# A change to a kernel

A Trainium2 kernel in raw Bass. Each change is traced through the code before it is run; then its result is given, and at the end why.

## The inputs

From the reference program:

~~~python
kernel_name = 'mk_gnn_preln_d2_gnn_r32_714f70'
~~~

The reference program's inputs, by name, type and shape:

~~~text
x: float32 [3125, 128]
src: int32 [53125]
dst: int32 [53125]
L0_gnn_W_in: float32 [128, 128]
L0_gnn_b_in: float32 [128]
L0_gnn_W1: float32 [128, 256]
L0_gnn_b1: float32 [256]
L0_gnn_W2: float32 [256, 128]
L0_gnn_b2: float32 [128]
L0_gnn_clearance: float32 [1]
L1_gnn_W1: float32 [128, 128]
L1_gnn_b1: float32 [128]
L1_gnn_W2: float32 [128, 128]
L1_gnn_b2: float32 [128]
~~~

## The kernel

This version passes the check below. Parts that the changes do not touch are left out, as marked.

~~~python
from contextlib import ExitStack
import concourse.bass as bass
from concourse import mybir
F32 = mybir.dt.float32
F16 = mybir.dt.float16
I32 = mybir.dt.int32
ALU = mybir.AluOpType
ACT = mybir.ActivationFunctionType
AX = mybir.AxisListType
NODES = 3125
P = 128
FULL = NODES // P
LAST = NODES - FULL * P
TILES = FULL + 1
SHORT = TILES - 1
STACK = 64
EDGES = 53125
FEAT = 128
HID = 256
STEPS = 12
DT = 0.5
EPS = 1e-5
GROUP_TILES = 4
GROUPS = [(0, 4), (4, 4), (8, 4), (12, 4), (16, 4), (21, 4), (20, 1)]
NG = len(GROUPS)
TAIL = NG - 1
SPANS = [(k0 * P, min(nt * P, NODES - k0 * P)) for k0, nt in GROUPS]
K_ORDER = [(k, g) for g, (k0, nt) in enumerate(GROUPS[:TAIL]) for k in range(k0, k0 + nt) if k != SHORT]
K_ORDER += [(SHORT, TAIL - 1), (GROUPS[TAIL][0], TAIL)]
HEAD = 2 * GROUP_TILES
LAST_HEAD = GROUP_TILES
WIN = 5
WINDOWS = NODES // WIN
WQ = 125
WCOLS = WINDOWS // WQ
WROW = TILES * WIN
SLOTS = 128
CHUNK = EDGES // WQ
BANK_WIN = 4
BANKS = 3
BATCH = BANKS * BANK_WIN
BATCHES = WINDOWS // BATCH
RUN = 2
EVERY = 4
TURN_AT = [2 + EVERY * g for g in range(NG)]
PROD_AT = [b + EVERY // 2 for b in TURN_AT]
LO_AT = [b + 4 for b in PROD_AT]
ENTRY_BATCHES = (LO_AT[-1] + 2) // 2 * 2
PACK = 4096
LANES = 32
BLOCK = NODES // 5
HALVES = [(0, 313), (313, BLOCK - 313)]
SUB = 5
TURNS = CHUNK // SUB
OPEN = 1
SCRATCH = TILES * FEAT + 512 + 128 + 1024 + 256 + 512
SPLIT_TOP = 14
LN_SCALE = 2.0**11
ROW_BOUND = 12.0
def gnn_kernel(nc, x, src, dst, W_in, b_in, W1, b1, W2, b2, clearance, G1, gb1, G2, gb2, out):
    ctx = ExitStack()
    with ctx:
        def sb(name, shape, dt):
            return ctx.enter_context(nc.sbuf_tensor(name, shape, dt))
        def sem(name):
            return ctx.enter_context(nc.semaphore(name))
        rdeg_dram = nc.dram_tensor("rdeg_scratch", (NODES,), F32).ap()
        dinv_dram = nc.dram_tensor("dinv_scratch", (NODES,), F32).ap()
        deg_dram = nc.dram_tensor("deg_scratch", (NODES,), F32).ap()
        packed_dram = nc.dram_tensor("packed_scratch", (EDGES,), I32).ap()
        x2_dram = nc.dram_tensor("x2_scratch", (NODES, FEAT), F32).ap()
        rest_dram = nc.dram_tensor("rest_scratch", (TILES, P, NODES), F16).ap()
# ... lines 73 to 76 left out
        lo = sb("lo", [P, TILES, FEAT], F16)
        w_in = sb("w_in", [FEAT, FEAT], F32)
        w1 = sb("w1", [FEAT, HID], F32)
        w2 = sb("w2", [FEAT, 2, FEAT], F32)
        wg = sb("wg", [FEAT, 2, FEAT], F32)
        bias = sb("bias", [P, 4, FEAT], F32)
        b1c = sb("b1c", [FEAT, 2], F32)
        ident = sb("ident", [P, P], F32)
        rest_tile = sb("rest_tile", [P, GROUP_TILES * P], F16)
        cols = sb("cols", [128, 300], F32)
        flag = sb("flag", [1, 1], I32)
        scratch = sb("scratch", [128, SCRATCH], F32)
        at = [0]
        def col(n):
            at[0] += n
            return cols[:, at[0] - n:at[0]]
        decay = col(1)
        keep = col(1)
        now_keep = col(1)
        first_scale = col(1)
        deg_sum = col(1)
        ones_col = col(1)
# ... lines 99 to 112 left out
        root = col(TILES)
        dinv = col(TILES)
        assert at[0] <= 300
        spare = cols[:, at[0] - 4 * TILES:at[0]]
        stats2 = spare[:, 0:12 * 6].rearrange("p (k s) -> p k s", s=6)
        guess = spare[:, 12 * 6:12 * 6 + TILES]
        row = scratch[:, 0:NODES]
        xload = scratch[:, 0:TILES * FEAT].rearrange("p (k f) -> p k f", f=FEAT)
        o = TILES * FEAT
        agg = [scratch[:, o:o + 512], scratch[:, o + 512:o + 640]]
        o += 640
        hid = [scratch[:, o:o + 1024].rearrange("p (h n) -> p h n", h=2),
               scratch[:, o + 1024:o + 1280].rearrange("p (h n) -> p h n", h=2)]
        squares = scratch[:, o:o + 2 * FEAT].rearrange("p (i f) -> p i f", i=2)
        ones_all = scratch[:, o + 2 * FEAT:o + 3 * FEAT]
        o += 1280
        act_out = scratch[:, o:o + 512]
        stats = scratch[:, o:o + TILES * 6].rearrange("p (k s) -> p k s", s=6)
        ones_row = scratch[0:1, o - 256:o - 128]
        assert o + 512 == SCRATCH
        half = scratch[:, :].bitcast(F16)
        nl, nr = 128 * BATCH, WROW * BATCH
        count_l = half[:, 0:128 * RUN].rearrange("p (i w) -> p i w", w=RUN)
        o = 128 * RUN
        count_r = half[:, o:o + WROW * RUN].rearrange("p (i w) -> p i w", w=RUN)
        o += WROW * RUN
        Lb, Rb = [], []
        for _ in range(2):
            Lb.append(half[:, o:o + nl].rearrange("p (b i w) -> p b i w", b=BATCH // RUN, w=RUN))
            Rb.append(half[:, o + nl:o + nl + nr].rearrange("p (b i w) -> p b i w", b=BATCH // RUN, w=RUN))
            o += nl + nr
        key_l = half[:, o:o + WINDOWS]
        key_r = half[:, o + 626:o + 626 + WINDOWS]
        o += 1252
        assert o <= SCRATCH * 2
        late = adj_flat[:, 0:(TILES - 1) * NODES].bitcast(F32).rearrange("p (r c) -> p r c", c=NODES)
        yT = [late[:, 4 * i:4 * i + 4, 1302:1302 + P] for i in range(2)]
        o = 0
        e_dst = scratch[0:WQ, o:o + CHUNK]
        e_src = scratch[0:WQ, o + CHUNK:o + 2 * CHUNK]
        o += 2 * CHUNK
        e_sk = scratch[0:WQ, o:o + CHUNK]
        e_raw = scratch[0:WQ, o + CHUNK:o + 2 * CHUNK]
        o += 2 * CHUNK
        h = 2 * o
        c625 = half[0:WQ, h:h + BLOCK]
        h += BLOCK + 1
        gL = half[0:WQ, h:h + SUB * 128].rearrange("p (c i) -> p c i", c=SUB)
        h += SUB * 128
        gR = half[0:WQ, h:h + SUB * BLOCK].rearrange("p (c i) -> p c i", c=SUB)
        h += SUB * BLOCK + 1
        g_one = half[0:WQ, h:h + 128]
        g_zero = half[0:WQ, h + 128:h + 256]
        h += 256
        g_rest = half[:, h:h + BLOCK]
        h += BLOCK + 1
        g_deg = scratch[0:1, h // 2:h // 2 + BLOCK]
        assert h // 2 + BLOCK <= SCRATCH
        room = adj_flat[0:WQ, :].bitcast(F32)
        roomi = adj_flat[0:WQ, :].bitcast(I32)
        o = [0]
        def place(n, like=room):
            o[0] += n
            return like[:, o[0] - n:o[0]]
        e_in_d = place(CHUNK + 1, roomi)
        e_in_s = place(CHUNK, roomi)
# ... lines 179 to 195 left out
        lane_i = place(WINDOWS, talli)
        row_i = place(WINDOWS, talli)
        ones16 = place(1, tall).bitcast(F16)
        o[0] += o[0] % 2
        steps16 = place((WIN + 1) * (WINDOWS + 1) // 2, tall).bitcast(F16)[:, 0:(WIN + 1) * WINDOWS].rearrange(
            "p (d q) -> p d q", d=WIN + 1)
        assert o[0] <= TILES * NODES // 2
        ps = ctx.enter_context(nc.psum_tensor("ps", [128, 8, 512], F32))
        ps_agg = [ps[:, 0, :], ps[:, 1, :], ps[:, 2, :]]
        ps_hid = [ps[:, 3, :], ps[:, 4, :]]
        ps_hid_tail = [ps[:, 7, 0:P], ps[:, 7, P:2 * P]]
        ps_out = [ps[:, 5, :], ps[:, 6, :]]
        s_x = [sem(f"x_loaded{g}") for g in range(NG)]
        s_w = sem("weights_loaded")
        s_dst = sem("destinations_loaded")
        s_src = sem("sources_loaded")
        s_decay = sem("clearance_loaded")
        s_b_in = sem("entry_weights_loaded")
        s_const = sem("search_constants_made")
        s_ident = sem("identity_made")
        s_counts = sem("one_hot_counts_made")
        s_here = sem("chunk_choices_ready")
        s_packed = sem("packed_edges_ready")
        s_packed_out = sem("packed_edges_stored")
        s_chunk = sem("chunk_rows_ready")
        s_start = sem("window_starts_ready")
        s_wedges = [sem(f"window_edges_loaded{g}") for g in range(WCOLS)]
        s_keys = sem("window_edges_based")
        s_keysT = sem("window_edges_transposed")
        s_edge = sem("slot_edges_ready")
        s_bits = sem("slot_fields_ready")
        s_steps = sem("destination_steps_ready")
        s_counted = sem("destination_steps_summed")
        s_ln = sem("norm_factors_ready")
        s_deg = sem("degrees_counted")
        s_degsum = sem("degrees_summed")
        s_flag = sem("flag_ready")
# ... lines 233 to 241 left out
        s_yTc = sem("entry_columns_copied")
        s_e = sem("entry_products_ready")
        s_v = sem("vector_chain")
        s_kc = sem("window_keys_copied")
# ... lines 246 to 299 left out
        def rows(t, dram, g):
            k0, nt = GROUPS[g]
            k1 = min(k0 + nt, FULL)
            pairs = [(t[:, k0:k1, :], dram[k0 * P:k1 * P, :].rearrange("(k p) f -> p k f", p=P))]
            if k0 + nt == TILES:
                pairs.append((t[0:LAST, SHORT, :], dram[FULL * P:NODES, :]))
            return pairs
        def parts(g):
            return 2 if sum(GROUPS[g]) == TILES else 1
        def tiles_of(t, g):
            k0, nt = GROUPS[g]
            return t[:, k0:k0 + nt, :].rearrange("p k f -> p (k f)")
        def window_layout(a):
            return a.rearrange("(g q d) -> q g d", g=WCOLS, q=WQ)
        @block.sync
        def _(sp):
# ... lines 316 to 336 left out
            with sp.If(missed != 0):
# ... lines 338 to 349 left out
                sp.wait_ge(g_degs, 16 * (5 + OPEN))
                sp.dma_start(rest_dram[SHORT, STACK:P, :], rest_dram[SHORT, 0:STACK, :]).then_inc(g_pair, 16)
                sp.dma_start(deg[0:WQ, :].rearrange("p (g d) -> p g d", g=WCOLS), window_layout(deg_dram)
                             ).then_inc(g_degl, 16)
# ... lines 354 to 360 left out
            sp.wait_ge(s_last[2], 1)
            sp.dma_start(adj[STACK:P, SHORT, :], adj[0:STACK, SHORT, :]).then_inc(s_pair, 16)
            sp.dma_start(row, rdeg_dram.rearrange("(a n) -> a n", a=1).broadcast_to((128, NODES))
                         ).then_inc(s_norms_in, 16)
            with nc.allow_non_contiguous_dma("a column of one float per node"):
# ... lines 366 to 369 left out
            for g in range(NG + 2):
# ... lines 371 to 374 left out
                if g >= 2:
# ... lines 376 to 378 left out
                    for sbuf, dram in rows(state, x2_dram, b):
                        sp.dma_start(dram, sbuf).then_inc(s_x2o[b], 16)
                    sp.dma_start(row[:, c0:c0 + n], dinv_dram[c0:c0 + n].rearrange("(a n) -> a n", a=1).broadcast_to((128, n))
                                 ).then_inc(s_dinv[b], 16)
            for g in range(NG):
                sp.wait_ge(c_lo[1], g + 1)
                for sbuf, dram in rows(state, x2_dram, g):
                    sp.dma_start(sbuf, dram).then_inc(s_x2i[g], 16)
            for g in range(NG):
                sp.wait_ge(c_use[1], g + 1)
                for sbuf, dram in rows(state, out, g):
                    sp.dma_start(dram, sbuf).then_inc(s_res, 16)
            sp.wait_ge(s_res, 16 * (NG + 1))
        @block.gpsimd
        def _(pool):
            big = dict(allow_small_or_imprecise_dtypes=True)
            nc.gpsimd.memset(e_in_d[:, CHUNK:CHUNK + 1], 1 << 20)
            nc.gpsimd.memset(state[:, SHORT, :], 0.0).then_inc(s_pad, 1)
            nc.gpsimd.iota(thresholds, pattern=[[WIN, WINDOWS]], base=0, channel_multiplier=0, **big)
            nc.gpsimd.iota(chunk_d[:, CHUNK + 1:CHUNK + 2], pattern=[[0, 1]], base=0, channel_multiplier=CHUNK, **big)
            nc.gpsimd.iota(wfirst, pattern=[[WQ * WIN, WCOLS]], base=0, channel_multiplier=WIN, **big).then_inc(s_const, 1)
            nc.gpsimd.memset(ident[:, :], 0.0).then_inc(s_ident, 1)
            pool.wait_ge(s_ident, 1)
            nc.gpsimd.memset(ones16, 1.0)
            nc.gpsimd.memset(ones_col, 1.0)
            nc.gpsimd.memset(ones_row, 1.0)
            nc.gpsimd.affine_select(out=ident[:, :], in_=ident[:, :], compare_op=ALU.not_equal, fill=1.0,
                                    base=0, pattern=[[-1, P]], channel_multiplier=1).then_inc(s_ident, 1)
            nc.gpsimd.memset(lo[:, SHORT, :], 0.0)
            nc.gpsimd.memset(dinv_col[:, SHORT:TILES], 0.0)
            nc.gpsimd.iota(count_l, pattern=[[1, 128], [0, RUN]], base=0, channel_multiplier=0, **big)
            nc.gpsimd.iota(count_r.rearrange("p (k d) w -> p k d w", d=WIN), pattern=[[1, TILES], [LANES, WIN], [0, RUN]],
                           base=1, channel_multiplier=0, **big).then_inc(s_counts, 1)
            pool.wait_ge(s_packed_out, 32)
            for g in range(WCOLS):
                pool.wait_ge(s_start, g + 1)
                nc.gpsimd.indirect_dma_start(
                    wedge_i[:, g, :], None, packed_dram.rearrange("(n o) -> n o", o=1),
                    bass.IndirectOffsetOnAxis(ap=start_i[:, g:g + 1], axis=0)).then_inc(s_wedges[g], 16)
            pool.wait_ge(s_ln, 1)
            for g, (k0, nt) in enumerate(GROUPS):
                for k in range(k0, k0 + nt):
                    last = nc.gpsimd.tensor_scalar(state[:, k, :], state[:, k, :], ln_a[:, k:k + 1], ln_b[:, k:k + 1],
                                                   ALU.mult, ALU.add)
                last.then_inc(s_y, 1)
            pool.wait_ge(s_flag, 1)
            missed = pool.value_load(flag[0:1, 0:1], min_val=0, max_val=1)
            with pool.If(missed != 0):
                pool.wait_ge(s_last[2], 1)
                nc.gpsimd.iota(c625, pattern=[[1, BLOCK]], base=0, channel_multiplier=0, **big).then_inc(g_count, 1)
                pool.wait_ge(g_pair, 16)
                def stream_rest(turn, g):
                    c0, n = SPANS[g]
                    with pool.Fori(0, TILES) as k:
                        pool.wait_ge(s_restu, (turn * NG + g) * TILES + k + OPEN)
                        pool.dma_start(rest_tile[:, 0:n],
                                       rest_dram[bass.ds(k, 1), :, c0:c0 + n].rearrange("k p d -> p (k d)")
                                       ).then_inc(s_rest[g], 16)
                with pool.Fori(0, STEPS + 2) as t:
                    for g in range(NG):
                        stream_rest(t, g)
        @block.tensor
        def _(pe):
            for done in (*s_mm, g_done, s_restu, s_hid, s_out):
                pe.sem_inc(done, OPEN)
            pe.wait_ge(s_here, 1)
            for g in range(WCOLS):
                nc.tensor.matmul(ps[0:WQ, g, 0:CHUNK + 2], here[:, g * WQ:(g + 1) * WQ], chunk_d, start=True, stop=True
                                 ).then_inc(s_chunk, 1)
            pe.wait_ge(s_ident, 2)
            for g in range(WCOLS):
                pe.wait_ge(s_keys, g + 1)
                nc.tensor.transpose(ps[:, g, 0:WQ], wedge[:, g, :], ident[0:WQ, 0:WQ]).then_inc(s_keysT, 1)
            pe.wait_ge(s_steps, 1)
            for g in range(WCOLS):
                for d in range(WIN + 1):
                    mm = nc.tensor.matmul(ps[0:WQ, 6, g * (WIN + 1) + d:g * (WIN + 1) + d + 1],
                                          steps16[:, d, g * WQ:(g + 1) * WQ], ones16[:, 0:1], start=True, stop=True)
            mm.then_inc(s_counted, 1)
            def degree_total():
                pe.wait_ge(s_deg, 1)
                nc.tensor.matmul(ps[0:1, 6, 64:65], deg_sum[0:WQ, :], ones_col[0:WQ, :], start=True, stop=True
                                 ).then_inc(s_degsum, 1)
            def entry_transpose(g):
                k0, nt = GROUPS[g]
                pe.wait_ge(s_y, g + 1)
                if g == 0:
                    pe.wait_ge(s_flag, 1)
                else:
                    pe.wait_ge(s_yTc, g)
                for i in range(nt):
                    mm = nc.tensor.transpose(ps[:, 6, i * P:(i + 1) * P], state[:, k0 + i, :], ident[:, :])
                mm.then_inc(s_yT, 1)
            def entry_product(g):
                k0, nt = GROUPS[g]
                pe.wait_ge(s_b_in, 32)
                pe.wait_ge(s_yTc, g + 1)
                if g >= 1:
                    pe.wait_ge(s_upd, g)
                nc.tensor.matmul(ps[:, 7, 0:nt * FEAT], ones_row, bias[0:1, 0:1, :].broadcast_to((1, nt, FEAT)),
                                 start=True, stop=False)
                for i in range(nt):
                    mm = nc.tensor.matmul(ps[:, 7, i * FEAT:(i + 1) * FEAT], yT[g % 2][:, i, :], w_in[:, :],
                                          start=False, stop=(i == nt - 1))
                mm.then_inc(s_e, 1)
            def window(buf, w, bank, place):
                b, i_ = w // RUN, w % RUN
                target = bank[:, 0:BANK_WIN * WROW].rearrange("p (k c) -> p k c", k=TILES)
                return nc.tensor.matmul(target[:, :, place * WIN:(place + 1) * WIN], Lb[buf][:, b, :, i_],
                                        Rb[buf][:, b, :, i_].rearrange("p (k d) -> p k d", d=WIN),
                                        start=True, stop=True)
            def multiply(u, i):
                pe.wait_ge(s_lr[u], i + 1)
                pe.wait_ge(s_ev[u], i + OPEN)
                for w in range(BATCH):
                    mm = window(u, w, ps[:, 3 * u + w // BANK_WIN, :], w % BANK_WIN)
                mm.then_inc(s_mm[u], 1)
            for b in range(ENTRY_BATCHES):
                multiply(b % 2, b // 2)
                if b == 1:
                    degree_total()
                if b in TURN_AT:
                    entry_transpose(TURN_AT.index(b))
                if b in PROD_AT:
                    entry_product(PROD_AT.index(b))
            with pe.Fori(ENTRY_BATCHES // 2, BATCHES // 2) as i:
                for u in range(2):
                    multiply(u, i)
            pe.wait_ge(s_last[0], 1)
            window(0, 0, ps[:, 6, :], 0).then_inc(s_last[1], 1)
            missed = pe.value_load(flag[0:1, 0:1], min_val=0, max_val=1)
            with pe.If(missed != 0):
                pe.wait_ge(s_last[2], 1)
                pe.wait_ge(g_conv, 1)
                def tile_sum(j, number, left):
                    first = (j * (TILES + 1) + number) * TURNS
                    pe.wait_ge(g_ready, first + 1)
                    for b, (c0, n) in enumerate(HALVES):
                        nc.tensor.matmul(ps[:, b, 0:n], g_zero, c625[:, c0:c0 + n], start=True, stop=False)
                    with pe.Fori(0, TURNS) as c:
                        pe.wait_ge(g_ready, first + c + 1)
                        for s in range(SUB):
                            for b, (c0, n) in enumerate(HALVES):
                                mm = nc.tensor.matmul(ps[:, b, 0:n], left(s), gR[:, s, c0:c0 + n],
                                                      start=False, stop=False)
                        mm.then_inc(g_done, 1)
                    for b, (c0, n) in enumerate(HALVES):
                        mm = nc.tensor.matmul(ps[:, b, 0:n], g_zero, c625[:, c0:c0 + n], start=False, stop=True)
                    mm.then_inc(g_tile, 1)
                with pe.Fori(0, 5) as j:
                    with pe.Fori(0, TILES) as k:
# ... lines 530 to 534 left out
                pe.wait_ge(g_degk, 5 + OPEN)
            def edge_sums(turn, g, split, first, part=(0, TILES)):
                c0, n = SPANS[g]
                bank = ps_agg[2 if g == TAIL else g % 2][:, 0:n]
                his, los = split
                def product(values, k, is_first, is_last):
                    return nc.tensor.matmul(bank, values[:, k, :], adj[:, k, c0:c0 + n], start=is_first, stop=is_last)
                for at in range(*part):
                    k, owner = K_ORDER[at]
                    if g == 0 and owner == 0:
                        if at == 0:
                            pe.wait_ge(his, first + 1)
                            for i in range(GROUP_TILES):
                                product(hi, K_ORDER[i][0], i == 0, False)
                            pe.wait_ge(los, first + 1)
                            for i in range(GROUP_TILES):
                                mm = product(lo, K_ORDER[i][0], False, False)
                        continue
                    if g == 0:
# ... lines 554 to 556 left out
                    if k == K_ORDER[-1][0]:
                        with pe.If(missed != 0):
                            with pe.Fori(0, TILES) as r:
                                pe.wait_ge(s_rest[g], (turn * TILES + r + 1) * 16)
                                nc.tensor.matmul(bank, hi[:, bass.ds(r, 1), :].rearrange("p k f -> p (k f)"),
                                                 rest_tile[:, 0:n], start=False, stop=False)
                                nc.tensor.matmul(bank, lo[:, bass.ds(r, 1), :].rearrange("p k f -> p (k f)"),
                                                 rest_tile[:, 0:n], start=False, stop=False).then_inc(s_restu, 1)
                    product(hi, k, at == 0, False)
                    if k != SHORT:
                        mm = product(lo, k, False, k == K_ORDER[-1][0])
                return mm
            pe.wait_ge(s_last[2], 1)
            pe.wait_ge(s_w, 16 * 8)
            def step(t, last):
                def hidden(g):
                    n = SPANS[g][1]
                    pe.wait_ge(s_aggT, t * NG + g + 1 + OPEN)
                    pe.wait_ge(s_gelu, t * 2 * NG + (2 * g if g < TAIL else 0) + OPEN)
                    for h in range(2):
                        nc.tensor.matmul(ps_hid_tail[h] if g == TAIL else ps_hid[h][:, 0:n], w1[:, h * FEAT:(h + 1) * FEAT],
                                         agg[g == TAIL][:, 0:n], start=True, stop=True).then_inc(s_hid, 1)
                def outputs(g):
                    nt = GROUPS[g][1]
                    pe.wait_ge(s_gelu, t * 2 * NG + 2 * g + 2 + OPEN)
                    pe.wait_ge(s_tanh, t * NG + (g if g < TAIL else 0) + OPEN)
                    for i in range(nt):
                        for h in range(2):
                            mm = nc.tensor.matmul(ps_out[g == TAIL][:, i * FEAT:(i + 1) * FEAT],
                                                  hid[g == TAIL][:, h, i * P:(i + 1) * P], w2[:, h, :],
                                                  start=(h == 0), stop=(h == 1))
                    mm.then_inc(s_out, 1)
                for g in range(NG):
                    if g == 0:
# ... lines 591 to 608 left out
            with pe.Fori(0, STEPS - 1) as t:
                step(t, False)
            step(STEPS - 1, True)
            for layer in range(2):
                def product(g):
                    nt = GROUPS[g][1]
                    pe.wait_ge(c_aggT[layer], g + 1)
                    if 0 < g < TAIL:
                        pe.wait_ge(c_use[layer], g)
                    for i in range(nt):
                        mm = nc.tensor.matmul(ps_out[g == TAIL][:, i * FEAT:(i + 1) * FEAT],
                                              agg[g == TAIL][:, i * P:(i + 1) * P], wg[:, layer, :],
                                              start=True, stop=True)
                    mm.then_inc(c_out[layer], 1)
                for g in range(NG):
                    if 2 <= g < TAIL:
# ... lines 625 to 628 left out
                              (LAST_HEAD if layer == 0 and g == 0 else 0, TILES)).then_inc(c_agg[layer], 1)
                    if g >= 1:
                        product(g - 1)
                    if layer == 0 and g == 3:
                        pe.wait_ge(s_sq, 1)
                        nc.tensor.matmul(ps[:, 7, 0:1], ones_all, top[:, 0:1], start=True, stop=True).then_inc(s_sqT, 1)
                product(TAIL)
        @block.scalar
        def _(act):
            def split_hi(group, state_count, factor):
                act.wait_ge(s_upd, state_count)
                nc.scalar.activation(tiles_of(hi, group), tiles_of(state, group), ACT.Copy, scale=factor
                                     ).then_inc(s_hi, 1)
            for done in (*s_ev, s_gelu, s_tanh):
                act.sem_inc(done, OPEN)
            with nc.allow_non_contiguous_dma("one float on every partition"):
                act.dma_start(decay, clearance.rearrange("(a f) -> a f", a=1).broadcast_to((128, 1))).then_inc(s_decay, 16)
            act.dma_start(w_in[:, :], W_in).then_inc(s_b_in, 16)
            act.dma_start(bias[0:1, 0, :], b_in.rearrange("(a f) -> a f", a=1)).then_inc(s_b_in, 16)
            act.wait_ge(s_packed_out, 32)
            act.dma_start(w1[:, :], W1).then_inc(s_w, 16)
            act.dma_start(w2[:, :, :], W2.rearrange("(h p) f -> p h f", p=FEAT)).then_inc(s_w, 16)
            act.dma_start(wg[:, 0, :], G1).then_inc(s_w, 16)
            act.dma_start(wg[:, 1, :], G2).then_inc(s_w, 16)
            for i, b in enumerate((b2, gb1, gb2)):
                act.dma_start(bias[:, i + 1, :], b.rearrange("(a f) -> a f", a=1).broadcast_to((P, FEAT))
                              ).then_inc(s_w, 16)
            with nc.allow_non_contiguous_dma("a bias of 256 as two columns"):
                act.dma_start(b1c[:, :], b1.rearrange("(h p) -> p h", p=FEAT)).then_inc(s_w, 16)
            def slot_edges(g):
                act.wait_ge(s_keysT, g + 1)
                nc.scalar.activation(edge_i[:, g * WQ:(g + 1) * WQ], ps[:, g, 0:WQ], ACT.Relu).then_inc(s_edge, 1)
            def slot_keys(g):
                act.wait_ge(s_bits, g + 1)
                q = slice(g * WQ, (g + 1) * WQ)
                nc.scalar.activation(key_l[:, q], row_i[:, q], ACT.Copy)
                nc.scalar.activation(key_r[:, q], lane_i[:, q], ACT.Copy).then_inc(s_kc, 1)
# ... lines 666 to 672 left out
            def entry_copy(g):
                nt = GROUPS[g][1]
                act.wait_ge(s_yT, g + 1)
                if g >= 2:
                    act.wait_ge(s_e, g - 1)
                nc.scalar.activation(yT[g % 2][:, 0:nt, :], ps[:, 6, 0:nt * P].rearrange("p (k f) -> p k f", f=P),
                                     ACT.Relu).then_inc(s_yTc, 1)
            def entry_tanh(g):
                act.wait_ge(s_e, g + 1)
                nc.scalar.activation(tiles_of(state, g), ps[:, 7, 0:GROUPS[g][1] * FEAT], ACT.Tanh).then_inc(s_upd, 1)
            def evict(u, i):
                act.wait_ge(s_mm[u], i + 1 + OPEN)
                nc.scalar.activation(
                    adj[:, :, bass.ds((i * 2 + u) * BATCH * WIN, BATCH * WIN)].rearrange(
                        "p k (b c) -> p b k c", b=BANKS),
                    ps[:, 3 * u:3 * u + 3, 0:BANK_WIN * WROW].rearrange(
                        "p b (k c) -> p b k c", k=TILES), ACT.Copy).then_inc(s_ev[u], 1)
            for b in range(ENTRY_BATCHES):
                evict(b % 2, b // 2)
                if b in TURN_AT:
                    entry_copy(TURN_AT.index(b))
                if b in PROD_AT:
                    entry_tanh(PROD_AT.index(b))
                    split_hi(PROD_AT.index(b), PROD_AT.index(b) + 1, first_scale)
            with act.Fori(ENTRY_BATCHES // 2, BATCHES // 2) as i:
                for u in range(2):
                    evict(u, i)
            act.wait_ge(s_last[1], 1)
            nc.scalar.activation(
                adj[:, :, NODES - WIN:NODES],
                ps[:, 6, 0:BANK_WIN * WROW].rearrange("p (k c) -> p k c", k=TILES)[:, :, 0:WIN],
                ACT.Copy).then_inc(s_last[2], 1)
            act.wait_ge(s_deg1, 1)
            nc.scalar.activation(root[0:WQ, :], root[0:WQ, :], ACT.Sqrt).then_inc(s_sqrt, 1)
            def step(t, last):
                def gelu(g):
                    n = SPANS[g][1]
                    act.wait_ge(s_out, t * NG + (g if g < TAIL else 0) + OPEN)
                    for h in range(2):
                        act.wait_ge(s_hid, t * 2 * NG + 2 * g + (2 if g == TAIL else h + 1) + OPEN)
                        nc.scalar.activation(hid[g == TAIL][:, h, 0:n],
                                             ps_hid_tail[h] if g == TAIL else ps_hid[h][:, 0:n], ACT.Gelu,
                                             bias=b1c[:, h:h + 1], scale=now_unscale
                                             ).then_inc(s_gelu, 1)
                def tanh(g):
                    n = GROUPS[g][1] * FEAT
                    act.wait_ge(s_bias, t * NG + g + 1)
                    act.wait_ge(s_upd, (t + 1) * NG + g)
                    nc.scalar.activation(act_out[:, 0:n], ps_out[g == TAIL][:, 0:n], ACT.Tanh
                                         ).then_inc(s_tanh, 1)
                def next_hi(g):
                    split_hi(g, (t + 1) * NG + g + 1, next_scale[:, :])
                def norm_hi(g):
                    act.wait_ge(s_t, g + 1)
                    nc.scalar.activation(tiles_of(hi, g), tiles_of(state, g), ACT.Relu).then_inc(c_hi[0], 1)
# ... lines 728 to 756 left out
            with act.Fori(0, STEPS - 1) as t:
                step(t, False)
            step(STEPS - 1, True)
            act.wait_ge(s_top, 1)
# ... lines 761 to 766 left out
        def _(dve):
            chain = [0]
            def link(ins):
                chain[0] += 1
                ins.then_inc(s_v, 1)
                dve.wait_ge(s_v, chain[0])
            V = nc.vector
# ... lines 774 to 784 left out
            link(V.tensor_scalar(past, thresholds, chunk_d[:, CHUNK:CHUNK + 1], None, ALU.is_gt))
            V.scalar_tensor_tensor(out=here, in0=thresholds, scalar=first, in1=past, op0=ALU.is_gt, op1=ALU.subtract
                                   ).then_inc(s_here, 1)
            for g in range(WCOLS):
# ... lines 789 to 801 left out
            link(V.memset(pow2, 1.0 / (2 * DT)))
            link(V.tensor_tensor_scan(bound[:, 1:STEPS + 1], decay.broadcast_to((128, STEPS)), pow2[:, 1:STEPS + 1], 2.0,
                                      ALU.mult, ALU.add))
            def power_of_two(dst_, inverse, src_):
                link(V.tensor_scalar(dst_.bitcast(I32), src_.bitcast(I32), 0x7F800000, None, ALU.bitwise_and))
                link(V.tensor_scalar(inverse.bitcast(I32), dst_.bitcast(I32), -1.0, float(254 << 23),
                                     ALU.mult, ALU.add))
            power_of_two(pow2, scale, bound)
            link(V.tensor_scalar(scale, scale, 2.0**SPLIT_TOP, None, ALU.mult))
            V.tensor_scalar(first_scale, scale[:, 0:1], 1 / DT, None, ALU.mult)
            V.tensor_scalar(unscale, pow2, 2.0**-SPLIT_TOP * DT, None, ALU.mult).then_inc(s_tab, 1)
            mv = mean_var[:, :].rearrange("p (k s) -> p k s", s=2)
            def row_statistics(g):
                k0, nt = GROUPS[g]
                for k in range(k0, k0 + nt):
                    last_ = V.bn_stats(stats[:, k, :], state[:, k, :])
                return last_
            def variances():
                for k in range(TILES):
                    last_ = V.bn_aggr(mv[:, k, :], stats[:, k, :])
                link(last_)
                return V.tensor_scalar(ln_b[:, :], mv[:, :, 1], EPS, None, ALU.add)
            def key_group(g):
                dve.wait_ge(s_wedges[g], 16)
                V.tensor_scalar(wedge[:, g, :], wedge_i[:, g, :], wbase[:, g:g + 1], float(LANES * 1023), ALU.subtract,
                                ALU.min).then_inc(s_keys, 1)
            def key_fields(g):
                dve.wait_ge(s_edge, g + 1)
                q = slice(g * WQ, (g + 1) * WQ)
                V.tensor_scalar(row_i[:, q], edge_i[:, q], P - 1, None, ALU.bitwise_and)
                V.tensor_scalar(lane_i[:, q], edge_i[:, q], 7, None, ALU.arith_shift_right).then_inc(s_bits, 1)
# ... lines 833 to 841 left out
            def degree_steps():
                dve.wait_ge(s_kc, WCOLS)
                for d in range(WIN + 1):
                    last_ = V.tensor_scalar(steps16[:, d, :], key_r, float(LANES * d + 1), None, ALU.is_ge)
                last_.then_inc(s_steps, 1)
            def degrees():
                dve.wait_ge(s_counted, 1)
                sums = ps[0:WQ, 6, 0:WCOLS * (WIN + 1)].rearrange("p (g d) -> p g d", d=WIN + 1)
                link(V.tensor_copy(root[0:WQ, :].rearrange("p (g d) -> p g d", d=WIN), sums[:, :, 1:WIN + 1]))
                link(V.tensor_tensor(deg[0:WQ, :].rearrange("p (g d) -> p g d", d=WIN), sums[:, :, 0:WIN],
                                     root[0:WQ, :].rearrange("p (g d) -> p g d", d=WIN), ALU.subtract))
                V.tensor_reduce(deg_sum[0:WQ, :], deg[0:WQ, :], AX.X, ALU.add).then_inc(s_deg, 1)
            def norm_factors():
                dve.wait_ge(s_std, 1)
                link(V.reciprocal(ln_a[:, :], ln_a[:, :]))
                V.scalar_tensor_tensor(out=ln_b[:, :], in0=mv[:, :, 0], scalar=-1.0, in1=ln_a[:, :], op0=ALU.mult,
                                       op1=ALU.mult).then_inc(s_ln, 1)
            def lo_of(group, values, factor):
                k0, nt = GROUPS[group]
                k1 = min(k0 + nt, FULL)
                op = ALU.max if factor is None else ALU.mult
                if k1 < k0 + nt:
                    V.scalar_tensor_tensor(out=hi[STACK:P, SHORT, :], in0=values[0:STACK, SHORT, :],
                                           scalar=0.0 if factor is None else factor[0:STACK, :],
                                           in1=hi[0:STACK, SHORT, :], op0=op, op1=ALU.subtract)
                return V.scalar_tensor_tensor(out=lo[:, k0:k1, :], in0=values[:, k0:k1, :],
                                              scalar=0.0 if factor is None else factor,
                                              in1=hi[:, k0:k1, :], op0=op, op1=ALU.subtract)
            def split_lo(group, hi_count, factor):
                dve.wait_ge(s_hi, hi_count)
                lo_of(group, state, factor).then_inc(s_lo, 1)
            def bias_of(row_, nt):
                return bias[:, row_:row_ + 1, :].broadcast_to((P, nt, FEAT))
            def one_hots(u, first_window, nw):
                b, w = max(nw // RUN, 1), min(nw, RUN)
                for buf, keys, counts in ((Lb[u], key_l, count_l), (Rb[u], key_r, count_r)):
                    m = buf.shape[2]
                    k_ = keys[:, bass.ds(first_window, nw)].rearrange("p (b o w) -> p b o w", o=1, w=w)
                    c_ = counts[:, :, 0:w].rearrange("p (o i) w -> p o i w", o=1)
                    last_ = V.tensor_tensor(buf[:, 0:b, :, 0:w], c_.broadcast_to((128, b, m, w)),
                                            k_.broadcast_to((128, b, m, w)), ALU.is_equal)
                return last_
            def batch(u, i):
                dve.wait_ge(s_mm[u], i + OPEN)
                one_hots(u, (i * 2 + u) * BATCH, BATCH).then_inc(s_lr[u], 1)
            dve.wait_ge(s_counts, 1)
            for b in range(ENTRY_BATCHES):
# ... lines 889 to 899 left out
                if b in LO_AT:
                    split_lo(LO_AT.index(b), LO_AT.index(b) + 1, first_scale)
            with dve.Fori(ENTRY_BATCHES // 2, BATCHES // 2) as i:
                for u in range(2):
# ... lines 904 to 907 left out
            with dve.If(missed != 0):
# ... lines 909 to 916 left out
                def turns(j, number, with_left):
                    first_turn = (j * (TILES + 1) + number) * TURNS
                    with dve.Fori(0, TURNS) as c:
                        dve.wait_ge(g_conv, j * per_block + number + 2)
                        dve.wait_ge(g_done, first_turn + c + OPEN)
                        for s in range(SUB):
                            at_ = bass.ds(c * SUB + s, 1)
                            if with_left:
                                V.tensor_scalar(gL[:, s, :], c625[:, 0:128], e_sk[:, at_], None, ALU.is_equal)
                            last_ = V.tensor_scalar(gR[:, s, :], c625, e_dst[:, at_], None, ALU.is_equal)
                        last_.then_inc(g_ready, 1)
                    dve.wait_ge(g_tile, j * (TILES + 1) + number + 1)
                per_block = TILES + 2
                with dve.Fori(0, 5) as j:
                    V.tensor_copy(e_sk, e_src).then_inc(g_conv, 1)
                    with dve.Fori(0, TILES) as k:
# ... lines 933 to 938 left out
                        for b, (c0, n_) in enumerate(HALVES):
                            last = V.tensor_tensor(
                                adj[:, bass.ds(k, 1), bass.ds(j * BLOCK + c0, n_)].rearrange("p k d -> p (k d)"),
                                ps[:, b, 0:n_], g_rest[:, c0:c0 + n_], ALU.subtract)
                        last.then_inc(g_kept, 1)
                        V.tensor_scalar(e_sk, e_sk, -float(P), None, ALU.add).then_inc(g_conv, 1)
                    turns(j, TILES, False)
                    dve.wait_ge(g_degs, (j + OPEN) * 16)
                    for b, (c0, n_) in enumerate(HALVES):
# ... lines 948 to 960 left out
            def step(t, last):
                def means(g):
                    c0, n_ = SPANS[g]
                    dve.wait_ge(s_agg, t * NG + g + 1)
                    dve.wait_ge(s_hid, t * 2 * NG + (2 * g if g < TAIL else 0) + OPEN)
                    V.tensor_tensor(agg[g == TAIL][:, 0:n_], ps_agg[2 if g == TAIL else g % 2][:, 0:n_],
                                    row[:, c0:c0 + n_], ALU.mult).then_inc(s_aggT, 1)
                def add_bias(g):
                    nt = GROUPS[g][1]
                    dve.wait_ge(s_out, t * NG + g + 1 + OPEN)
                    p_ = ps_out[g == TAIL][:, 0:nt * FEAT].rearrange("p (k f) -> p k f", f=FEAT)
                    V.tensor_tensor(p_, p_, bias_of(1, nt), ALU.add).then_inc(s_bias, 1)
                def update(g):
                    n_ = GROUPS[g][1] * FEAT
                    dve.wait_ge(s_tanh, t * NG + g + 1 + OPEN)
                    V.scalar_tensor_tensor(out=tiles_of(state, g), in0=tiles_of(state, g), scalar=now_keep,
                                           in1=act_out[:, 0:n_], op0=ALU.mult, op1=ALU.add).then_inc(s_upd, 1)
                def next_lo(g):
                    split_lo(g, (t + 1) * NG + g + 1, next_scale[:, :])
# ... lines 980 to 983 left out
                if last:
                    last_step(means, add_bias, update)
                    return
                for g in range(TAIL):
                    if g >= 2:
# ... lines 989 to 1008 left out
            def add_loops(g):
                k0, nt = GROUPS[g]
                k1 = min(k0 + nt, FULL)
                diag = adj_flat[:, k0 * span:k1 * span].rearrange("p (k r) -> p k r", r=span)[:, :, 0:P]
                last_ = V.tensor_tensor(diag, diag, ident[:, :].rearrange("p (o d) -> p o d", o=1).broadcast_to((P, k1 - k0, P)),
                                        ALU.add)
                if k1 < k0 + nt:
                    for p0 in (0, STACK):
                        corner = adj_flat[p0:p0 + LAST, FULL * span:FULL * span + LAST]
                        last_ = V.tensor_tensor(corner, corner, ident[p0:p0 + LAST, p0:p0 + LAST], ALU.add)
                last_.then_inc(s_diag, 1)
# ... lines 1020 to 1037 left out
            def row_factors(k0, k1):
                k_ = slice(k0, k1)
                a_, b_, t_ = ln_a[:, k_], ln_b[:, k_], guess[:, k_]
                link(V.tensor_scalar(b_, mv[:, k_, 1], EPS, None, ALU.add))
                link(V.tensor_scalar(t_.bitcast(I32), b_.bitcast(I32), 1, None, ALU.arith_shift_right))
# ... lines 1043 to 1051 left out
            def norm_rows(g):
                k0, nt = GROUPS[g]
                dve.wait_ge(s_fac, 1 if g < 3 else 2 if g < 5 else 3)
                dve.wait_ge(s_x2o[g], 16 * parts(g))
                for k in range(k0, k0 + nt):
                    last_ = V.tensor_scalar(state[:, k, :], state[:, k, :], ln_a[:, k:k + 1], ln_b[:, k:k + 1],
                                            ALU.mult, ALU.add)
                last_.then_inc(s_t, 1)
            def norm_lo(g):
                dve.wait_ge(s_t, g + 1)
                dve.wait_ge(c_hi[0], g + 1)
                lo_of(g, state, None).then_inc(c_lo[0], 1)
# ... lines 1064 to 1104 left out
                def scaled(g):
                    c0, n_ = SPANS[g]
                    dve.wait_ge(c_agg[layer], g + 1)
                    if layer == 0:
                        dve.wait_ge(s_dinv[g], 16)
                    if 0 < g < TAIL:
                        dve.wait_ge(c_out[layer], g)
                    V.tensor_tensor(agg[g == TAIL][:, 0:n_], ps_agg[2 if g == TAIL else g % 2][:, 0:n_],
                                    row[:, c0:c0 + n_], ALU.mult).then_inc(c_aggT[layer], 1)
# ... lines 1114 to 1135 left out
                def next_layer_lo(g):
                    dve.wait_ge(c_hi[1], g + 1)
                    lo_of(g, state, top[:, 2:3]).then_inc(c_lo[1], 1)
# ... lines 1139 to 1171 left out
_INS = ["x", "src", "dst", "L0_gnn_W_in", "L0_gnn_b_in", "L0_gnn_W1", "L0_gnn_b1", "L0_gnn_W2", "L0_gnn_b2",
        "L0_gnn_clearance", "L1_gnn_W1", "L1_gnn_b1", "L1_gnn_W2", "L1_gnn_b2"]
_OUTS = [((NODES, FEAT), "float32")]
def kernel(**inputs):
# ... lines 1176 to 1181 left out
    for name in _INS:
        a = _np.ascontiguousarray(inputs[name])
        arrays[f"in_{name}_dram"] = a
        args.append(nc.dram_tensor(f"in_{name}_dram", a.shape, _mybir.dt.from_np(a.dtype), kind="ExternalInput").ap())
    for i, (shape, dtype) in enumerate(_OUTS):
        dt = _mybir.dt.from_np(_np.dtype(dtype))
        args.append(nc.dram_tensor(f"out_{i}_dram", shape, dt, kind="ExternalOutput").ap())
# ... lines 1189 to 1193 left out
~~~

## The check

Each version is built for the chip and then run in the instruction-level simulator with its race detector on. The run must end, and the outputs must be finite and agree with the reference within bounds. A version can fail by a data race, a semaphore race, a deadlock, NaN or inf, wrong values, a read of memory that it has not written, or a refusal by the build. The simulator fills memory that was never written with NaN and refuses most reads of bytes that still belong to an earlier tile.

## Change 1, to the kernel above

~~~diff
--- before.py
+++ after.py
@@ -4,6 +4,7 @@
 F32 = mybir.dt.float32
 F16 = mybir.dt.float16
 I32 = mybir.dt.int32
+BF16 = mybir.dt.bfloat16
 ALU = mybir.AluOpType
 ACT = mybir.ActivationFunctionType
 AX = mybir.AxisListType
@@ -128,7 +129,6 @@
         o += 1280
         act_out = scratch[:, o:o + 512]
         stats = scratch[:, o:o + TILES * 6].rearrange("p (k s) -> p k s", s=6)
-        ones_row = scratch[0:1, o - 256:o - 128]
         assert o + 512 == SCRATCH
         half = scratch[:, :].bitcast(F16)
         nl, nr = 128 * BATCH, WROW * BATCH
@@ -146,6 +146,10 @@
         o += 1252
         assert o <= SCRATCH * 2
         late = adj_flat[:, 0:(TILES - 1) * NODES].bitcast(F32).rearrange("p (r c) -> p r c", c=NODES)
+        terms = STACK + 1
+        halves = [late[0:terms, 8, c:c + FEAT // 2].bitcast(BF16) for c in range(1302, 1302 + 2 * FEAT, FEAT // 2)]
+        bias_ones, bias_terms, term_hi, term_mid = halves
+        term_rest = [late[0:terms, 9, c:c + FEAT] for c in range(1302, 1302 + 2 * FEAT, FEAT)]
         yT = [late[:, 4 * i:4 * i + 4, 1302:1302 + P] for i in range(2)]
         o = 0
         e_dst = scratch[0:WQ, o:o + CHUNK]
@@ -211,6 +215,9 @@
         s_src = sem("sources_loaded")
         s_decay = sem("clearance_loaded")
         s_b_in = sem("entry_weights_loaded")
+        s_b_room = sem("entry_bias_cleared")
+        s_terms = sem("entry_bias_terms_ready")
+        s_tc = sem("entry_bias_chain")
         s_const = sem("search_constants_made")
         s_ident = sem("identity_made")
         s_counts = sem("one_hot_counts_made")
@@ -401,14 +408,31 @@
             pool.wait_ge(s_ident, 1)
             nc.gpsimd.memset(ones16, 1.0)
             nc.gpsimd.memset(ones_col, 1.0)
-            nc.gpsimd.memset(ones_row, 1.0)
             nc.gpsimd.affine_select(out=ident[:, :], in_=ident[:, :], compare_op=ALU.not_equal, fill=1.0,
                                     base=0, pattern=[[-1, P]], channel_multiplier=1).then_inc(s_ident, 1)
             nc.gpsimd.memset(lo[:, SHORT, :], 0.0)
+            nc.gpsimd.memset(bias_ones, 1.0)
+            nc.gpsimd.memset(bias[0:terms, 0, :], 0.0).then_inc(s_b_room, 1)
             nc.gpsimd.memset(dinv_col[:, SHORT:TILES], 0.0)
             nc.gpsimd.iota(count_l, pattern=[[1, 128], [0, RUN]], base=0, channel_multiplier=0, **big)
             nc.gpsimd.iota(count_r.rearrange("p (k d) w -> p k d w", d=WIN), pattern=[[1, TILES], [LANES, WIN], [0, RUN]],
                            base=1, channel_multiplier=0, **big).then_inc(s_counts, 1)
+            pool.wait_ge(s_b_in, 64)
+            b_ = bias[0:terms, 0, :]
+            nc.gpsimd.tensor_copy(term_hi, b_).then_inc(s_tc, 1)
+            pool.wait_ge(s_tc, 1)
+            nc.gpsimd.tensor_tensor(term_rest[0], b_, term_hi, ALU.subtract).then_inc(s_tc, 1)
+            pool.wait_ge(s_tc, 2)
+            nc.gpsimd.tensor_copy(term_mid, term_rest[0]).then_inc(s_tc, 1)
+            pool.wait_ge(s_tc, 3)
+            nc.gpsimd.tensor_tensor(term_rest[1], term_rest[0], term_mid, ALU.subtract).then_inc(s_tc, 1)
+            pool.wait_ge(s_tc, 4)
+            nc.gpsimd.tensor_copy(bias_terms[0:32, :], term_hi[0:32, :]).then_inc(s_tc, 1)
+            pool.wait_ge(s_tc, 5)
+            nc.gpsimd.tensor_copy(bias_terms[32:64, :], term_mid[32:64, :]).then_inc(s_tc, 1)
+            pool.wait_ge(s_tc, 6)
+            nc.gpsimd.tensor_copy(bias_terms[64:terms, :], term_rest[1][64:terms, :]).then_inc(s_terms, 1)
+            pool.wait_ge(s_terms, 1)
             pool.wait_ge(s_packed_out, 32)
             for g in range(WCOLS):
                 pool.wait_ge(s_start, g + 1)
@@ -469,18 +493,25 @@
                 for i in range(nt):
                     mm = nc.tensor.transpose(ps[:, 6, i * P:(i + 1) * P], state[:, k0 + i, :], ident[:, :])
                 mm.then_inc(s_yT, 1)
-            def entry_product(g):
+            def entry_product(g, part):
                 k0, nt = GROUPS[g]
-                pe.wait_ge(s_b_in, 32)
+                if part == 1:
+                    for i in range(nt // 2, nt):
+                        mm = nc.tensor.matmul(ps[:, 7, i * FEAT:(i + 1) * FEAT], yT[g % 2][:, i, :], w_in[:, :],
+                                              start=False, stop=(i == nt - 1))
+                    mm.then_inc(s_e, 1)
+                    return
+                pe.wait_ge(s_b_in, 64)
+                pe.wait_ge(s_terms, 1)
                 pe.wait_ge(s_yTc, g + 1)
                 if g >= 1:
                     pe.wait_ge(s_upd, g)
-                nc.tensor.matmul(ps[:, 7, 0:nt * FEAT], ones_row, bias[0:1, 0:1, :].broadcast_to((1, nt, FEAT)),
+                nc.tensor.matmul(ps[:, 7, 0:nt * FEAT], bias_ones,
+                                 bias_terms.rearrange("p (o f) -> p o f", o=1).broadcast_to((terms, nt, FEAT)),
                                  start=True, stop=False)
-                for i in range(nt):
-                    mm = nc.tensor.matmul(ps[:, 7, i * FEAT:(i + 1) * FEAT], yT[g % 2][:, i, :], w_in[:, :],
-                                          start=False, stop=(i == nt - 1))
-                mm.then_inc(s_e, 1)
+                for i in range(nt // 2):
+                    nc.tensor.matmul(ps[:, 7, i * FEAT:(i + 1) * FEAT], yT[g % 2][:, i, :], w_in[:, :],
+                                     start=False, stop=False)
             def window(buf, w, bank, place):
                 b, i_ = w // RUN, w % RUN
                 target = bank[:, 0:BANK_WIN * WROW].rearrange("p (k c) -> p k c", k=TILES)
@@ -500,7 +531,9 @@
                 if b in TURN_AT:
                     entry_transpose(TURN_AT.index(b))
                 if b in PROD_AT:
-                    entry_product(PROD_AT.index(b))
+                    entry_product(PROD_AT.index(b), 0)
+                if b - 1 in PROD_AT:
+                    entry_product(PROD_AT.index(b - 1), 1)
             with pe.Fori(ENTRY_BATCHES // 2, BATCHES // 2) as i:
                 for u in range(2):
                     multiply(u, i)
@@ -644,7 +677,9 @@
             with nc.allow_non_contiguous_dma("one float on every partition"):
                 act.dma_start(decay, clearance.rearrange("(a f) -> a f", a=1).broadcast_to((128, 1))).then_inc(s_decay, 16)
             act.dma_start(w_in[:, :], W_in).then_inc(s_b_in, 16)
-            act.dma_start(bias[0:1, 0, :], b_in.rearrange("(a f) -> a f", a=1)).then_inc(s_b_in, 16)
+            act.wait_ge(s_b_room, 1)
+            for p in (0, 32, 64):
+                act.dma_start(bias[p:p + 1, 0, :], b_in.rearrange("(a f) -> a f", a=1)).then_inc(s_b_in, 16)
             act.wait_ge(s_packed_out, 32)
             act.dma_start(w1[:, :], W1).then_inc(s_w, 16)
             act.dma_start(w2[:, :, :], W2.rearrange("(h p) f -> p h f", p=FEAT)).then_inc(s_w, 16)
@@ -691,9 +726,9 @@
                 evict(b % 2, b // 2)
                 if b in TURN_AT:
                     entry_copy(TURN_AT.index(b))
-                if b in PROD_AT:
-                    entry_tanh(PROD_AT.index(b))
-                    split_hi(PROD_AT.index(b), PROD_AT.index(b) + 1, first_scale)
+                if b - 1 in PROD_AT:
+                    entry_tanh(PROD_AT.index(b - 1))
+                    split_hi(PROD_AT.index(b - 1), PROD_AT.index(b - 1) + 1, first_scale)
             with act.Fori(ENTRY_BATCHES // 2, BATCHES // 2) as i:
                 for u in range(2):
                     evict(u, i)
~~~

### Trace

1. The hunks, in order.
- Adds `BF16`.
- Removes `ones_row`, a view of `scratch`.
- Adds `bias_ones`, `bias_terms`, `term_hi`, `term_mid` (bf16, 65×128, row 8 of `late`) and `term_rest[0..1]` (fp32, 65×128, row 9 of `late`); `late` aliases `adj_flat`.
- Adds semaphores `s_b_room`, `s_terms`, `s_tc`.
- GpSimd: drops the `ones_row` memset, adds memsets of `bias_ones` and `bias[0:65, 0, :]`, then a seven-instruction chain that builds `bias_terms`.
- TensorE: `entry_product` splits into parts 0 and 1 on bank 7; the bias matmul becomes bf16 with 65 rows; `s_b_in` is awaited at 64.
- TensorE loop: part 0 at `b in PROD_AT`, part 1 one batch later.
- ScalarE: waits on `s_b_room`, loads `b_in` to partitions 0, 32, 64.
- ScalarE loop: `entry_tanh` and `split_hi` move one batch later.

2. Count on `s_b_in`. One DMA for `w_in` and three for the bias give 4×16 = 64. Both waits ask for 64, the full total, so only all four completions meet it. The zero memset precedes the three loads through `act.wait_ge(s_b_room, 1)`.

3. The chain. Each step waits on `s_tc` at 1 to 6 and each value has one possible producer, since the next increment is issued only after the wait. All operands are SBUF, the slices start at partitions 0, 32 and 64, and the element sizes align (fp32 column 1302 and steps of 64). With ones on 65 rows the matmul sums hi from row 0, mid from row 32 and the rounded rest from row 64; the other rows hold 0 − 0. The sum restores the bias to about 24 bits. `bias_ones` is written before `s_b_room`, which precedes the loads, which precede `s_terms`, so its read is ordered.

4. Where do the new views lie? A row of `late` is 3125 fp32 words. Row 8 columns 1302 to 1557 are words 26302 to 26557; row 9 gives 29427 to 29682. In fp16 terms row 8 holds `adj` tiles 16 and 17, and the columns are 2604 to 3115 of tile 16; row 9 gives the same columns of tile 18. `evict` writes 60 columns a batch, so column 2604 falls in batch 43. `LO_AT[-1]` is 32 and `ENTRY_BATCHES` is 34. The last bias matmul is at b = 28, `multiply` of batch 43 follows on TensorE, and `evict` waits on `s_mm`; the Trainium skill, "PSUM — Partial Sum Buffer", states that matmuls complete in program order. Eviction therefore overwrites the terms after their last read.

5. Do `room` and `tall` reach those words early on? They also alias `adj_flat`, and the memset of `bias_ones` has no wait before it. The visible placements are 426, 425, 625, 625, 1 and 1878 words; reaching 26302 would need far more. Lines 179 to 195 are left out, so the total cannot be formed.

6. Does the new `pool.wait_ge(s_b_in, 64)` close a cycle? ScalarE issues the loads after `s_b_room`, which GpSimd raises before that wait, and before ScalarE's own `s_packed_out` wait. `s_const`, `s_ident` and `s_counts` are raised earlier. No cycle forms.

7. The moved products, by hand. `TURN_AT` = 2, 6, …, 26; `PROD_AT` = 4, 8, …, 28; `LO_AT` = 8, …, 32. Group 0: TensorE runs multiply(4), part 0 (needs `s_yTc` 1 from ScalarE's b = 2), multiply(5), part 1, raising `s_e` to 1. ScalarE runs evict(5), then `entry_tanh(0)`, `split_hi(0)`. At b = 6 `entry_copy(1)` follows. Group 3: part 0 at b = 16 waits on `s_upd` 3, raised at ScalarE's b = 13; `entry_copy(3)` at b = 14 waits on `s_e` 2, raised at TensorE's b = 9. Group 6 has nt = 1: part 0 runs `range(0)` products, part 1 runs `range(0, 1)`, so `mm` exists and carries the stop. b = 29 is below 34. `split_lo(g)` at 8 + 4g waits on `s_hi` from 5 + 4g, whose batch needs only one-hots up to 5 + 4g.

8. The open group on bank 7. Between the parts, multiply(odd b) uses u = 1, banks 3 to 5, with `start=True`; that clears bits only in those banks. `degree_total` and the transposes use bank 6. The bias matmul writes all 128 partitions and all `nt * FEAT` columns, so every product adds onto set bits. The operand types are bf16 with bf16 and the output is fp32.

9. Who else writes `bias[:, 0, :]`? The `s_w` loads write rows `i + 1` = 1 to 3, other bytes. No overlap.

10. What went with the removed lines? No wait was attached to the `ones_row` memset. Its view was `scratch[0:1, o - 256:o - 128]` with o = 3200 + 640 + 1280 = 5120, words 4864 to 4991. `hid[1]` is `scratch[:, 3840 + 1024:3840 + 1280]`, words 4864 to 5119, so `ones_row` was partition 0 of `hid[1][:, 0, 0:128]`. The memset was a write into the tail's hidden buffer.

11. Does anything read those words before writing them? The tail is group (20, 1), span (2560, 128), so `gelu` writes `hid[1][:, h, 0:128]` on all partitions before `outputs` reads `hid[1][:, h, 0:128]`, ordered by `s_gelu`. The removed memset was not covering that read.

12. The short tile and `hid[0]`. Group (21, 4) has n = 3125 − 2688 = 437, while `outputs` reads 512 columns; columns 437 to 511 hold values from earlier groups of the same step. The change leaves these lines alone.

13. Neighbours of the new GpSimd chain. It sits before the indirect DMAs and delays them only; `pool.wait_ge(s_terms, 1)` is met by its own last copy. The Trainium skill, "GPSIMD Engine Reference", warns that consecutive instructions there are no barrier between cores; each dependent pair has a semaphore wait, and the memset of `bias` is ordered through the DMA completions. `term_hi` read at the fifth step and `term_mid` at the sixth were completed at `s_tc` 1 and 3.

14. The `dinv_col` memset, now after `s_b_room`, is still followed by the `s_counts` increment and later GpSimd increments as before.

15. Weighing. No printed line gives a certain fault. The riskiest new access is the unguarded write into `late` rows 8 and 9, which aliases `adj_flat`: its later side is closed by `act.wait_ge(s_mm[u], i + 1 + OPEN)` in `evict`, and its earlier side depends on placements that are left out. A second risk is a build refusal of the mixed-type GpSimd subtract or the 65-row matmul, on which the Trainium skill does not say. The forecast is a pass.

Verdict before the run: it passes the check (chance of passing: 66 in 100).

### Result

The version passed the check. It also gave the right result on a Trainium2 chip.

## Why change 1 passed

A near version failed with a data race:

~~~text
RaceCondition: Serialization hazard (Pool instruction with Q7 core 0 reading SBUF partitions 64-79 then Pool instruction with Q7 core 4 reading SBUF partitions 64-79): the earlier instruction is Pool instruction #27 and engine Pool is only synchronized with Pool instructions through #26 when the current instruction issues; two Q7 cores both reading, or both writing, the same 16 SBUF partitions at the same time can corrupt data and hang the Pool engine (seen on trn2 hardware). Make the Pool engine wait for the earlier instruction's completion before it issues the current one.
Earlier instruction:
[cut]
~~~

From that version to this one:

~~~diff
--- before.py
+++ after.py
@@ -433,4 +433,5 @@
             pool.wait_ge(s_tc, 6)
             nc.gpsimd.tensor_copy(bias_terms[64:terms, :], term_rest[1][64:terms, :]).then_inc(s_terms, 1)
+            pool.wait_ge(s_terms, 1)
             pool.wait_ge(s_packed_out, 32)
             for g in range(WCOLS):
~~~

The weak place is the last copy of the new GpSimd chain, `tensor_copy(bias_terms[64:terms, :], term_rest[1][64:terms, :])`, which starts at partition 64. The line that keeps it right is `pool.wait_ge(s_terms, 1)` straight after it.

The deciding rule comes from the message: two Q7 cores must not both read, or both write, the same 16 partitions at once. No shared bytes are needed.

Without the wait, GpSimd is synchronized through #26 but not #27. That fits `pool.wait_ge(s_tc, 6)` covering the sixth instruction but not the seventh, so #27 is the last copy, the only instruction that the added line waits for; the message puts it on core 0. The later instruction is not named. It is likely the `tensor_scalar` on `state[:, k, :]` or the indirect DMA, with core 4 on partitions 64-79. Those later lines stand in the original kernel too, where no printed GpSimd instruction starts at partition 64.

No chip run of the near version is shown; this version was right on the chip.

The trace in hindsight. The forecast was right, but the real risk was missed. Step 13 saw `pool.wait_ge(s_terms, 1)` only as a wait that is met. Steps 2, 4, 7 and 8 carried the pass, and their numbers recount.

Step 13, "delays them only", is false: the chain also holds back the `tensor_scalar` on `state`, and its closing wait removes the reported hazard. Step 5, "has no wait before it", is false: `pool.wait_ge(s_ident, 1)` precedes that memset, though it orders only GpSimd's own work.

Steps 5 and 15 rested on left-out placements. The result settles them: no race was reported on the `late` views, and the mixed-type subtract and the 65-row matmul both built.

To carry over. When a change adds a GpSimd instruction that starts at a partition other than 0, check that GpSimd waits for that instruction's completion, or explicitly drains, before its next instruction in which a different Q7 core also reads, or also writes, the same 16 partitions. The check applies even when both only read and share no bytes.
